# A change to a kernel

A Trainium2 kernel in raw Bass. Each change is traced through the code before it is run; then its result is given, and at the end why.

## The inputs

From the reference program:

~~~python
kernel_name = 'mk_dlrm_tower_d1_rec_r8_2c91ea'
~~~

The reference program's inputs, by name, type and shape:

~~~text
dense_ctx: float32 [1024, 16]
ids: int32 [1024, 32]
tbl_0: float32 [1250, 16]
tbl_1: float32 [125000, 16]
tbl_2: float32 [1000, 16]
tbl_3: float32 [125000, 16]
tbl_4: float32 [1000, 16]
tbl_5: float32 [12500, 16]
tbl_6: float32 [1250, 16]
tbl_7: float32 [1000, 16]
tbl_8: float32 [1000, 16]
tbl_9: float32 [125000, 16]
tbl_10: float32 [1000, 16]
tbl_11: float32 [1000, 16]
tbl_12: float32 [1250, 16]
tbl_13: float32 [125000, 16]
tbl_14: float32 [1000, 16]
tbl_15: float32 [12500, 16]
tbl_16: float32 [125000, 16]
tbl_17: float32 [1000, 16]
tbl_18: float32 [1250, 16]
tbl_19: float32 [125000, 16]
tbl_20: float32 [12500, 16]
tbl_21: float32 [1000, 16]
tbl_22: float32 [1250, 16]
tbl_23: float32 [12500, 16]
tbl_24: float32 [12500, 16]
tbl_25: float32 [125000, 16]
tbl_26: float32 [1000, 16]
tbl_27: float32 [1000, 16]
tbl_28: float32 [1000, 16]
tbl_29: float32 [1250, 16]
tbl_30: float32 [12500, 16]
tbl_31: float32 [12500, 16]
W_top1: float32 [208, 512]
b_top1: float32 [512]
W_top2: float32 [512, 256]
b_top2: float32 [256]
W_top3: float32 [256, 1]
L0_rec_W0: float32 [32, 32, 64]
L0_rec_W1: float32 [32, 64, 64]
L0_rec_W2: float32 [32, 64, 64]
~~~

## The kernel

This version passes the check below.

~~~python
import concourse.bass as bass
from concourse import mybir
from contextlib import ExitStack
COPIES = "CCCCDABDABDABDABCDABCDABCDABCD"
LIST_PARTS = ((0, 16, 0, 5, 3, 4), (0, 16, 1, 16, 4, 4), (0, 16, 0, 18, 4, 3), (0, 8, 1, 0, 1, 4), (8, 8, 1, 4, 3, 4))
LAYER0_TILES = (0, 1, 2, 3, 4)
MATES = 104
def field_of(copy):
    return 8 * "ABCD".index(COPIES[copy // 8]) + copy % 8
def cin_tower_kernel(nc, dense_t, ids, table, first_row, w_top1, b_top1, w_top2, b_top2, w_top3,
                     w0_in, w0_swapped_in, w1_in, w2_in, y_out):
    fp32, i32 = mybir.dt.float32, mybir.dt.int32
    ALU, ACT = mybir.AluOpType, mybir.ActivationFunctionType
    P = 128
    _, PERIODS, GATHERS = ids.shape
    FIELDS = len(first_row)
    EMB = table.shape[1]
    HID = w1_in.shape[2]
    CTX, BATCH = dense_t.shape
    TOP1, TOP2 = w_top1.shape[1], w_top2.shape[1]
    BT = BATCH // PERIODS
    HALF = 512
    PART = HALF // 2
    N = 2 * HALF
    DH = EMB // 2
    QUAD = P // FIELDS
    EMBS = 2
    TILES = FIELDS // QUAD
    STEPS = 2 * TILES
    UNITS = 2
    QUADS = TILES // UNITS
    SUBS = 2 * PERIODS
    L0 = len(LAYER0_TILES)
    RING0 = 5
    GROUPS = [(0, 4), (4, 4)]
    FIRST = [(0, 2), (2, 2), (4, 1), (5, 3)]
    BUFFERS = 3
    LISTS = 3
    RING = 5
    YV = 96
    LENGTH = 8 * len(COPIES)
    LAST = PERIODS - 1
    def streams(j):
        if j == 0:
            return [(1, 0), (1, 1)]
        if j == SUBS - 1:
            return [(2, j - 1), (2, j)]
        return [(1, j + 1), (2, j - 1)]
    def slot_of(layer, s):
        return max(s - 1, 0) if layer == 1 else min(s + 1, SUBS - 1)
    def vector_units(j):
        a, b = streams(j)
        if 1 <= j < SUBS - 1:
            a, b = b, a
        if j == 1:
            return [(*stream, half, u) for half in range(2) for stream in (a, b) for u in range(UNITS)]
        if j == SUBS - 1:
            return [(*stream, half, u) for stream in (a, b) for half in range(2) for u in range(UNITS)]
        return [(*stream, half, u) for half in range(2) for u in range(UNITS) for stream in (a, b)]
    MADE = [unit for j in range(SUBS) for unit in vector_units(j)]
    def made(layer, s, half, u):
        return MADE.index((layer, s, half, u)) + 1
    def pairs_of(j, half, u):
        return 2 * UNITS * j + UNITS * half + u + 1
    def taken(layer, s, half, u):
        j = slot_of(layer, s)
        return pairs_of(j, half, u) if j < SUBS - 1 else made(layer, s, half, u) - pairs_of(j, 0, 0) + 1
    FIELDS_AT = {(0, 3): 2}
    SUM0 = {}
    for q in range(3, PERIODS):
        FIELDS_AT[2 * q - 5, 3] = q
    for q in range(2, PERIODS):
        SUM0[2 * q - 2, 0] = [(k, q) for k in range(3)]
        SUM0[2 * q - 2, 1] = [(k, q) for k in range(3, L0)]
    STRETCH = GATHERS // 4
    def stretches(q):
        if q < 2:
            return [(0, GATHERS, 0)]
        if q == 2:
            return [(0, 9, 0), (9, 4, pairs_of(0, 0, 0)), (13, 3, pairs_of(0, 0, 1))]
        return [(0, 5, pairs_of(0, 1, 0)), (5, 5, pairs_of(0, 1, 1))]
    TOWER = [(0, 4), (4, 4), (8, 4), (12, 2), (14, 2)]
    TOWER_AT = {(11, 1): (0, 0), (13, 1): (0, 1), (15, 1): (0, 2), (17, 1): (0, 3),
                (19, 1): (1, 0), (21, 1): (1, 1), (23, 1): (1, 2), (25, 1): (1, 3),
                (27, 1): (2, 0), (29, 0): (2, 1), (29, 2): (2, 2), (30, 0): (2, 3),
                (30, 1): (3, 0)}
    def top1_stages(g):
        return 2 if TOWER[g][1] == 4 else 1
    def stages(g):
        return top1_stages(g) + 2
    def stages_before(g):
        return sum(stages(a) for a in range(g))
    def on_vector(q):
        return q < 2
    def made_before(q, k, vector):
        return sum(on_vector(a) == vector for a in range(q + 1) for b in range(L0) if (a, b) < (q, k))
    def slot(q, t):
        return q % BUFFERS * TILES + t
    def wait_for(eng, sem, value):
        if value > 0:
            eng.wait_ge(sem, value)
    with ExitStack() as ctx:
        def sb(name, shape, dt=fp32):
            return ctx.enter_context(nc.sbuf_tensor(name, shape, dt))
        def ps(name, shape):
            return ctx.enter_context(nc.psum_tensor(name, shape, fp32))
        def sem(name):
            return ctx.enter_context(nc.semaphore(name))
        w0 = sb("w0", [P, L0, HID])
        w1 = sb("w1", [P, STEPS, HID])
        w2 = sb("w2", [P, STEPS, HID])
        t1a = sb("t1a", [P, TOP1])
        t1b = sb("t1b", [HID + CTX, TOP1])
        t2 = sb("t2", [P, TOP1 // P, TOP2])
        t3 = sb("t3", [P, TOP2 // P])
        b1 = sb("b1", [P, TOP1 // P])
        b2 = sb("b2", [P, TOP2 // P])
        ident = sb("ident", [P, P])
        idx = sb("idx", [P, PERIODS, GATHERS], i32)
        emb = [sb(f"emb{n}", [P, GATHERS * EMB]) for n in range(EMBS)]
        rows = sb("rows", [P, BUFFERS * TILES, N])
        mates = sb("mates", [P, N])
        prod0 = sb("prod0", [P, RING0, N])
        prod = sb("prod", [P, RING, QUADS, HALF])
        base = prod0[:, 0, 0:GATHERS].bitcast(i32)
        zin12 = [sb(f"zin12{n}", [P, N]) for n in range(2)]
        zin3_field = sb("zin3_field", [HID + FIELDS, N])
        zin3, field = zin3_field[0:HID, :], zin3_field[HID:HID + FIELDS, :]
        za = sb("za", [P, BATCH])
        zb_yv = sb("zb_yv", [P, BATCH])
        zb, yv = zb_yv[0:HID + CTX, :], zb_yv[YV:YV + 1, :]
        h1 = sb("h1", [P, TOP1 // P, 4 * BT])
        h2 = sb("h2", [P, TOP2 // P, 4 * BT])
        w3_row, b2_row = mates[:, 0:TOP2], mates[0:1, TOP2:2 * TOP2]
        ones, y_last = mates[0:1, HALF:HALF + P], mates[:, HALF + P:HALF + P + 1]
        w0_swapped = h1[:, :, :].rearrange("p m b -> p (m b)")[:, 0:L0 * HID].rearrange("p (t k) -> p t k", k=HID)
        x1 = [ps(f"x1{n}", [P, HALF]) for n in "ab"]
        x2 = [ps(f"x2{n}", [P, HALF]) for n in "ab"]
        acc = [ps(f"acc{n}", [P, HALF]) for n in "ab"]
        acc0 = ps("acc0", [P, HALF])
        spread = ps("spread", [P, HALF])
        tower = spread
        top2_last, y_row = acc[1], x1[1][0:1, 0:P]
        field_dram = nc.dram_tensor("field_dram", [LISTS, LENGTH, N], fp32, kind="Internal").ap()
        s_w0, s_w0sum, s_w12 = sem("s_w0"), sem("s_w0sum"), sem("s_w12")
        s_top, s_ctx = sem("s_top"), sem("s_ctx")
        s_idx, s_base, s_at = sem("s_idx"), sem("s_base"), sem("s_at")
        s_ident0, s_ident = sem("s_ident0"), sem("s_ident")
        s_gather = [sem(f"s_gather{n}") for n in range(EMBS)]
        s_turned, s_field, s_listed = sem("s_turned"), sem("s_field"), sem("s_listed")
        s_mates = sem("s_mates")
        s_rows = [sem(f"s_rows{g}") for g in range(len(GROUPS))]
        s_first = [sem(f"s_first{t}") for t in range(len(FIRST))]
        s_prod0v, s_prod0p = sem("s_prod0v"), sem("s_prod0p")
        s_prod, s_used = sem("s_prod"), sem("s_used")
        s_l0 = sem("s_l0")
        s_x1 = [sem(f"s_x1{n}") for n in "ab"]
        s_x2 = [sem(f"s_x2{n}") for n in "ab"]
        s_z1, s_z2, s_z3 = sem("s_z1"), sem("s_z2"), sem("s_z3")
        s_eight, s_half12, s_half3 = sem("s_eight"), sem("s_half12"), sem("s_half3")
        s_za, s_zb = sem("s_za"), sem("s_zb")
        s_tower, s_act, s_y = sem("s_tower"), sem("s_act"), sem("s_y")
        s_wide, s_ones = sem("s_wide"), sem("s_ones")
        s_last1, s_last_h1, s_last2 = sem("s_last1"), sem("s_last_h1"), sem("s_last2")
        s_last3, s_last_row, s_last_y = sem("s_last3"), sem("s_last_row"), sem("s_last_y")
        def tower_cols(g):
            first, count = TOWER[g]
            return slice(first * BT, (first + count) * BT)
        def sums_alone(s):
            return acc0 if s % 2 else acc[1]
        def last_group(g):
            return g == len(TOWER) - 1
        def top1_sums(g, j):
            width = TOWER[g][1] * BT
            return (x1[0], acc[0], *x2)[j][:, 0:width] if last_group(g) else tower[:, j * width:(j + 1) * width]
        def x_of(layer, s):
            return x2 if (layer, s) == (1, 1) else x1 if layer == 1 or s == SUBS - 1 else x2
        block = ctx.enter_context(nc.Block())
        @block.sync
        def _(sp):
            def list_fields(q):
                sp.wait_ge(s_field, q + 1)
                if q >= LISTS:
                    sp.wait_ge(s_prod, made(1, 2 * (q - LISTS), 0, UNITS - 1))
                for j, count, half, first, step, times in LIST_PARTS:
                    to = bass.AP(field_dram.tensor, (q % LISTS * LENGTH + first * 8) * N,
                                 [[HALF, 2 * count], [step * 8 * N, times], [1, HALF]])
                    part = bass.AP(zin3_field[:, :].tensor, (HID + 2 * j) * N + half * HALF,
                                   [[N, 2 * count], [0, times], [1, HALF]])
                    sp.dma_start(to, part).then_inc(s_listed, 16)
                sp.wait_ge(s_listed, (q + 1) * len(LIST_PARTS) * 16)
            def mates_in(q):
                wait_for(sp, s_prod0v, made_before(q, 0, True))
                wait_for(sp, s_prod0p, made_before(q, 0, False))
                part = bass.AP(field_dram.tensor, (q % LISTS * LENGTH + MATES) * N, [[N, P], [1, N]])
                sp.dma_start(mates[:, :], part).then_inc(s_mates, 16)
            def spread_rows(q, t, count, done):
                part = bass.AP(field_dram.tensor, (q % LISTS * LENGTH + t) * N, [[N, P], [1, count * N]])
                to = slot(q, t)
                sp.dma_start(rows[:, to:to + count, :], part).then_inc(done, 16)
            def rows_in(q, g):
                t, count = GROUPS[g]
                if q >= BUFFERS:
                    sp.wait_ge(s_prod, made(2, 2 * (q - BUFFERS) + 1, 1, g))
                wait_for(sp, s_rows[g], (q - 1) * 16)
                spread_rows(q, t, count, s_rows[g])
            sp.dma_start(idx[:, :, :], ids).then_inc(s_idx, 16)
            sp.dma_start(w0[:, :, :], w0_in).then_inc(s_w0, 16)
            sp.dma_start(w0_swapped, w0_swapped_in).then_inc(s_w0, 16)
            for w, w_in in ((w1, w1_in), (w2, w2_in)):
                sp.dma_start(w[:, :, :], w_in).then_inc(s_w12, 16)
            sp.dma_start(t1a[:, :], w_top1[0:P, :]).then_inc(s_top, 16)
            sp.dma_start(t1b[:, :], w_top1[P:, :]).then_inc(s_top, 16)
            sp.dma_start(t2[:, :, :], w_top2.rearrange("(t p) n -> p t n", p=P)).then_inc(s_top, 16)
            sp.dma_start(t3[:, :], w_top3.rearrange("(t p) o -> p (t o)", p=P),
                         allow_slow_non_contiguous=True).then_inc(s_top, 16)
            sp.dma_start(b1[:, :], b_top1.rearrange("(t p) -> p t", p=P),
                         allow_slow_non_contiguous=True).then_inc(s_top, 16)
            sp.dma_start(b2[:, :], b_top2.rearrange("(t p) -> p t", p=P),
                         allow_slow_non_contiguous=True).then_inc(s_top, 16)
            sp.dma_start(zb[HID:HID + CTX, :], dense_t).then_inc(s_ctx, 16)
            list_fields(0)
            mates_in(0)
            for g, (t, count) in enumerate(FIRST):
                spread_rows(0, t, count, s_first[g])
            for q in range(1, PERIODS):
                list_fields(q)
                mates_in(q)
                for g in range(len(GROUPS)):
                    rows_in(q, g)
            sp.wait_ge(s_prod0p, (PERIODS - 2) * L0)
            sp.dma_start(w3_row, bass.AP(w_top3.tensor, w_top3.offset, [[0, P], [1, TOP2]])).then_inc(s_wide, 16)
            sp.dma_start(b2_row, b_top2.rearrange("(o n) -> o n", o=1)).then_inc(s_wide, 16)
            for g in range(len(TOWER)):
                if last_group(g):
                    sp.wait_ge(s_last_y, 1)
                else:
                    sp.wait_ge(s_act, stages_before(g + 1))
                sp.dma_start(y_out[tower_cols(g), :].rearrange("b o -> o b"), yv[:, tower_cols(g)]).then_inc(s_y, 16)
            sp.wait_ge(s_y, len(TOWER) * 16)
        @block.gpsimd
        def _(pool):
            nc.gpsimd.memset(ident[:, :], 0.0).then_inc(s_ident0, 1)
            pool.wait_ge(s_ident0, 1)
            nc.gpsimd.affine_select(out=ident[:, :], in_=ident[:, :], compare_op=ALU.not_equal, fill=1.0,
                                    base=0, pattern=[[-1, P]], channel_multiplier=1).then_inc(s_ident, 1)
            def gather(q, first, count):
                if q >= PERIODS:
                    return
                if first == 0:
                    wait_for(pool, s_turned, q - EMBS + 1)
                for j in range(first, first + count):
                    pool.indirect_dma_start(
                        out=emb[q % EMBS][:, j * EMB:(j + 1) * EMB], out_offset=None, in_=table,
                        in_offset=bass.IndirectOffsetOnAxis(ap=idx[:, q, j:j + 1], axis=0)
                    ).then_inc(s_gather[q % EMBS], 16)
            def gather_early(q):
                for first, count, pairs in stretches(q):
                    wait_for(pool, s_used, pairs)
                    gather(q, first, count)
            def product0(q, k):
                t = LAYER0_TILES[k]
                if k == 0:
                    pool.wait_ge(s_mates, (q + 1) * 16)
                for g, (start, _) in enumerate(GROUPS):
                    if t == start:
                        pool.wait_ge(s_rows[g], q * 16)
                wait_for(pool, s_l0, q * L0 + k - RING0 + 1)
                nc.gpsimd.tensor_tensor(prod0[:, (q * L0 + k) % RING0, :], rows[:, slot(q, t), :], mates[:, :],
                                        ALU.mult).then_inc(s_prod0p, 1)
            def add_halves(z, n, done):
                by_d = z.rearrange("k (b d) -> k b d", d=EMB)
                nc.gpsimd.tensor_tensor(by_d[:, :, 0:DH], by_d[:, :, 0:DH], by_d[:, :, DH:EMB], ALU.add).then_inc(s_eight, 1)
                pool.wait_ge(s_eight, n)
                nc.gpsimd.tensor_tensor(by_d[:, :, 0:QUAD], by_d[:, :, 0:QUAD], by_d[:, :, QUAD:DH], ALU.add).then_inc(done, 1)
            def halve12(p):
                pool.wait_ge(s_z1, p + 1)
                pool.wait_ge(s_z2, 2 * p + 2)
                add_halves(zin12[p % 2][:, :], 2 * p + 1, s_half12)
            def halve3(p):
                pool.wait_ge(s_z3, 2 * p + 2)
                add_halves(zin3, 2 * p + 2, s_half3)
            pool.wait_ge(s_at, 1)
            gather_early(0)
            pool.wait_ge(s_turned, 1)
            gather_early(1)
            pool.wait_ge(s_l0, L0)
            gather_early(2)
            gather_early(3)
            halve12(0)
            gather(3, 10, 2)
            for q in range(2, PERIODS):
                gather(q + 1, 3 * STRETCH, STRETCH)
                for k in range(3):
                    product0(q, k)
                gather(q + 2, 0, STRETCH)
                for k in range(3, L0):
                    product0(q, k)
                gather(q + 2, STRETCH, STRETCH)
                if q > 2:
                    halve12(q - 2)
                gather(q + 2, 2 * STRETCH, STRETCH)
                halve3(q - 2)
            pool.wait_ge(s_prod0p, (PERIODS - 2) * L0)
            nc.gpsimd.memset(ones, 1.0).then_inc(s_ones, 1)
            halve12(LAST - 1)
            halve3(LAST - 1)
            halve12(LAST)
        @block.vector
        def _(dve):
            for f, row in enumerate(first_row):
                part = slice(f // GATHERS * BT, (f // GATHERS + 1) * BT)
                last = nc.vector.memset(base[part, f % GATHERS:f % GATHERS + 1], row)
            last.then_inc(s_base, 1)
            dve.wait_ge(s_base, 1)
            dve.wait_ge(s_idx, 16)
            base_row = base.rearrange("q (o j) -> q o j", o=1).to_broadcast([P, PERIODS, GATHERS])
            nc.vector.tensor_tensor(idx[:, :, :], idx[:, :, :], base_row, ALU.add).then_inc(s_at, 1)
            dve.wait_ge(s_w0, 32)
            nc.vector.tensor_tensor(w0[:, :, :], w0[:, :, :], w0_swapped, ALU.add).then_inc(s_w0sum, 1)
            def rows_wait(q, t):
                if q == 0:
                    for g, (start, _) in enumerate(FIRST):
                        if t == start:
                            dve.wait_ge(s_first[g], 16)
                else:
                    for g, (start, _) in enumerate(GROUPS):
                        if t == start:
                            dve.wait_ge(s_rows[g], q * 16)
            def product0(q, k):
                t = LAYER0_TILES[k]
                if k == 0:
                    dve.wait_ge(s_mates, (q + 1) * 16)
                rows_wait(q, t)
                wait_for(dve, s_l0, q * L0 + k - RING0 + 1)
                nc.vector.tensor_tensor(prod0[:, (q * L0 + k) % RING0, :], rows[:, slot(q, t), :], mates[:, :],
                                        ALU.mult).then_inc(s_prod0v, 1)
            def outer(layer, s, half, u):
                n = made(layer, s, half, u) - 1
                q, c = s // 2, s % 2
                if (layer, half, c) == (1, 0, 0):
                    for t in range(QUADS * u, QUADS * (u + 1)):
                        rows_wait(q, t)
                if u == 0:
                    dve.wait_ge((s_x1 if layer == 1 else s_x2)[half], s + 1)
                if n >= RING:
                    dve.wait_ge(s_used, taken(*MADE[n - RING]))
                at = slot(q, QUADS * u)
                xs = x_of(layer, s)[half][:, :].rearrange("q (o n) -> q o n", o=1).to_broadcast([P, QUADS, HALF])
                nc.vector.tensor_tensor(prod[:, n % RING, :, :], rows[:, at:at + QUADS, c * HALF:(c + 1) * HALF], xs,
                                        ALU.mult).then_inc(s_prod, 1)
            def sum_d(to, z, count, done):
                nc.vector.tensor_reduce(to, z[:, :].rearrange("k (b d) -> k b d", d=EMB)[:, :, 0:count],
                                        mybir.AxisListType.X, ALU.add).then_inc(done, 1)
            def sum12(p):
                dve.wait_ge(s_half12, p + 1)
                sum_d(za[:, p * BT:(p + 1) * BT], zin12[p % 2], QUAD, s_za)
            def sum3(p):
                if p < LAST:
                    dve.wait_ge(s_half3, p + 1)
                else:
                    dve.wait_ge(s_z3, 2 * p + 2)
                sum_d(zb[0:HID, p * BT:(p + 1) * BT], zin3, QUAD if p < LAST else EMB, s_zb)
            for k in range(L0):
                product0(0, k)
            for j in range(SUBS):
                for i, unit in enumerate(vector_units(j)):
                    outer(*unit)
                    if j % 2 == 1:
                        if i == 2 and j > 1:
                            sum12(j // 2 - 1)
                        if i == 5 and j == SUBS - 1:
                            sum12(LAST)
                        if i == 6 and j > 1:
                            sum3(j // 2 - 1)
                if j == 0:
                    for k in range(L0):
                        product0(1, k)
            sum3(LAST)
            dve.wait_ge(s_wide, 32)
            dve.wait_ge(s_last2, 1)
            nc.vector.scalar_tensor_tensor(w3_row, top2_last[:, 0:TOP2], 0.0, w3_row, ALU.max, ALU.mult,
                                           accum_out=y_last).then_inc(s_last3, 1)
        @block.tensor
        def _(pe):
            def turn_fields(q, towers):
                wait_for(pe, s_field, q)
                wait_for(pe, s_act, towers)
                pe.wait_ge(s_gather[q % EMBS], (q // EMBS + 1) * GATHERS * 16)
                by_d = emb[q % EMBS][:, :].rearrange("b (n d) -> b d n", d=DH)
                for d in range(DH):
                    part = slice(d % QUAD * FIELDS, (d % QUAD + 1) * FIELDS)
                    mm = nc.tensor.matmul(spread[part, d // QUAD * P:(d // QUAD + 1) * P], by_d[:, d, :], ident[:, :],
                                          start=True, stop=True)
                mm.then_inc(s_turned, 1)
            def contract(to, w, operand, first, last):
                for c in range(2):
                    mm = nc.tensor.matmul(to[c * HID:(c + 1) * HID, :], w, operand[:, c * HALF:(c + 1) * HALF],
                                          start=first, stop=last)
                return mm
            def layer0(k, q):
                if on_vector(q):
                    pe.wait_ge(s_prod0v, made_before(q, k, True) + 1)
                else:
                    pe.wait_ge(s_prod0p, made_before(q, k, False) + 1)
                if k == 0:
                    wait_for(pe, s_x1[1], 2 * q)
                    wait_for(pe, s_z1, q)
                contract(acc0, w0[:, k, :], prod0[:, (q * L0 + k) % RING0, :], k == 0, k == L0 - 1).then_inc(s_l0, 1)
            def outer(j, half, u):
                units = [(*stream, half, u) for stream in streams(j)]
                pe.wait_ge(s_prod, max(made(*unit) for unit in units))
                if (half, u) == (0, 0) and j >= 2:
                    pe.wait_ge(s_x2[1], j)
                for i in range(QUADS):
                    step = half * TILES + QUADS * u + i
                    for side, (layer, s, _, _) in enumerate(units):
                        mm = nc.tensor.matmul(acc[j % 2][side * HID:(side + 1) * HID, :],
                                              (w1 if layer == 1 else w2)[:, step, :],
                                              prod[:, (made(layer, s, half, u) - 1) % RING, i, :],
                                              start=(step == 0), stop=(step == STEPS - 1))
                mm.then_inc(s_used, 1)
            def outer_alone(s, half, u):
                n = made(2, s, half, u) - 1
                pe.wait_ge(s_prod, n + 1)
                if (half, u) == (0, 0):
                    if s % 2 == 0:
                        pe.wait_ge(s_x2[1], SUBS - 1)
                    else:
                        pe.wait_ge(s_z1, PERIODS)
                for i in range(QUADS):
                    step = half * TILES + QUADS * u + i
                    for c in range(2):
                        mm = nc.tensor.matmul(sums_alone(s)[c * HID:(c + 1) * HID, 0:PART],
                                              w2[:, step, :], prod[:, n % RING, i, c * PART:(c + 1) * PART],
                                              start=(step == 0), stop=(step == STEPS - 1))
                mm.then_inc(s_used, 1)
            def tower_step(g, stage, fields):
                first, count = TOWER[g]
                width = count * BT
                cols = tower_cols(g)
                parts = TOP1 // P // top1_stages(g)
                wait_for(pe, s_act, stages_before(g) + stage)
                pe.wait_ge(s_field, fields)
                if stage < top1_stages(g):
                    m = [slice((parts * stage + j) * P, (parts * stage + j + 1) * P) for j in range(parts)]
                    pe.wait_ge(s_za, first + count)
                    pe.wait_ge(s_zb, first + count)
                    for j in range(parts):
                        nc.tensor.matmul(top1_sums(g, j), t1a[:, m[j]], za[:, cols], start=True, stop=False)
                        mm = nc.tensor.matmul(top1_sums(g, j), t1b[:, m[j]], zb[:, cols], start=False, stop=True)
                elif stage == top1_stages(g):
                    for j in range(TOP2 // P):
                        for k in range(TOP1 // P):
                            mm = nc.tensor.matmul(tower[:, j * width:(j + 1) * width], t2[:, k, j * P:(j + 1) * P],
                                                  h1[:, k, 0:width], start=(k == 0), stop=(k == TOP1 // P - 1))
                else:
                    for k in range(TOP2 // P):
                        mm = nc.tensor.matmul(tower[0:1, 0:width], t3[:, k:k + 1], h2[:, k, 0:width],
                                              start=(k == 0), stop=(k == TOP2 // P - 1))
                mm.then_inc(s_tower, 1)
            def last_tower(g, fields):
                first, count = TOWER[g]
                cols = tower_cols(g)
                m = [slice(j * P, (j + 1) * P) for j in range(TOP1 // P)]
                pe.wait_ge(s_za, first + count)
                pe.wait_ge(s_z2, SUBS)
                pe.wait_ge(s_z3, SUBS - 2)
                for j in range(TOP1 // P):
                    nc.tensor.matmul(top1_sums(g, j), t1a[:, m[j]], za[:, cols], start=True, stop=False)
                tower_step(g - 1, 1, fields)
                pe.wait_ge(s_zb, first + count)
                for j in range(TOP1 // P):
                    nc.tensor.matmul(top1_sums(g, j), t1b[:, m[j]], zb[:, cols], start=False,
                                     stop=True).then_inc(s_last1, 1)
                pe.wait_ge(s_z3, SUBS - 1)
                pe.wait_ge(s_wide, 32)
                pe.wait_ge(s_ones, 1)
                nc.tensor.matmul(top2_last[:, 0:TOP2], ones, b2_row, start=True, stop=False)
                for k in range(TOP1 // P):
                    pe.wait_ge(s_last_h1, k + 1)
                    mm = nc.tensor.matmul(top2_last[:, 0:TOP2], h1[:, k, 0:count * BT], t2[:, k, :], start=False,
                                          stop=(k == TOP1 // P - 1))
                mm.then_inc(s_last2, 1)
                tower_step(g - 1, 2, fields)
                pe.wait_ge(s_last3, 1)
                nc.tensor.matmul(y_row, y_last, ident[:, :], start=True, stop=True).then_inc(s_last_row, 1)
            pe.wait_ge(s_ident, 1)
            turn_fields(0, 0)
            pe.wait_ge(s_w0sum, 1)
            for k in range(L0):
                layer0(k, 0)
            turn_fields(1, 0)
            pe.wait_ge(s_w12, 32)
            pe.wait_ge(s_top, 6 * 16)
            pe.wait_ge(s_ctx, 16)
            towers, turned = 0, 2
            for j in range(SUBS):
                for i in range(2 * UNITS if j < SUBS - 1 else 4 * UNITS):
                    if j < SUBS - 1:
                        outer(j, i // UNITS, i % UNITS)
                    else:
                        outer_alone(*vector_units(j)[i][1:])
                    if (j, i) == (0, 2 * UNITS - 1):
                        for k in range(L0):
                            layer0(k, 1)
                    if (j, i) in TOWER_AT:
                        g, stage = TOWER_AT[j, i]
                        tower_step(g, stage, turned)
                        towers += 1
                    if (j, i) in FIELDS_AT:
                        turn_fields(FIELDS_AT[j, i], towers)
                        turned += 1
                    for k, q in SUM0.get((j, i), []):
                        layer0(k, q)
            last_tower(len(TOWER) - 1, turned)
        @block.scalar
        def _(act):
            def fields_out(q):
                act.wait_ge(s_turned, q + 1)
                wait_for(act, s_listed, q * len(LIST_PARTS) * 16)
                by_d = field[:, :].rearrange("n (f g d b) -> n d g f b", f=2, g=DH // QUAD, b=BT)
                turned = spread[:, 0:2 * P].rearrange("q (g f b) -> q g f b", f=2, b=BT)
                for d in range(QUAD):
                    last = nc.scalar.activation(by_d[:, d, :, :, :], turned[d * FIELDS:(d + 1) * FIELDS, :, :, :], ACT.Copy)
                last.then_inc(s_field, 1)
            def relu_twice(to, src, done):
                for h in range(2):
                    last = nc.scalar.activation(to[h * HID:(h + 1) * HID, :], src, ACT.Relu)
                last.then_inc(done, 1)
            def relu_changed_over(to, src, done):
                for block in range(P // FIELDS):
                    of = (block + 1) % 2 * FIELDS
                    last = nc.scalar.activation(to[block * FIELDS:(block + 1) * FIELDS, :], src[of:of + FIELDS, :],
                                                ACT.Relu)
                last.then_inc(done, 1)
            def relu_by_d(to, src, c, count):
                by_d = to.rearrange("k (b d) -> k d b", d=EMB)
                return nc.scalar.activation(by_d[:, c * count:(c + 1) * count, :], src.rearrange("k (d b) -> k d b", b=BT),
                                            ACT.Relu)
            def layer0_of(s):
                return acc0[s % 2 * HID:(s % 2 + 1) * HID, :]
            def stream_of(layer, s):
                j = slot_of(layer, s)
                side = streams(j).index((layer, s))
                return acc[j % 2][side * HID:(side + 1) * HID, :]
            def input1(s, half):
                if s >= 2:
                    act.wait_ge(s_prod, made(1, 0 if s == 2 else s - 1, half, UNITS - 1))
                if half == 0:
                    act.wait_ge(s_l0, (s // 2 + 1) * L0)
                    relu_twice(x_of(1, s)[0], layer0_of(s), s_x1[0])
                else:
                    relu_changed_over(x_of(1, s)[1], layer0_of(s), s_x1[1])
            def input2(s, half):
                act.wait_ge(s_used, taken(1, s, 1, UNITS - 1))
                last = (1, 1) if s == 0 else (1, s) if s == SUBS - 1 else (2, s - 1)
                act.wait_ge(s_prod, made(*last, half, UNITS - 1))
                if half == 0:
                    relu_twice(x_of(2, s)[0], stream_of(1, s), s_x2[0])
                else:
                    relu_changed_over(x_of(2, s)[1], stream_of(1, s), s_x2[1])
            def z1(q):
                if q >= 2:
                    act.wait_ge(s_za, q - 1)
                for c in range(2):
                    last = relu_by_d(zin12[q % 2][0:HID, :], layer0_of(2 * q + c), c, DH)
                last.then_inc(s_z1, 1)
            def z2(s):
                act.wait_ge(s_used, taken(1, s, 1, UNITS - 1))
                relu_by_d(zin12[s // 2 % 2][HID:P, :], stream_of(1, s), s % 2, DH).then_inc(s_z2, 1)
            def z3(s):
                act.wait_ge(s_used, taken(2, s, 1, UNITS - 1))
                wait_for(act, s_zb, s // 2)
                if slot_of(2, s) < SUBS - 1:
                    last = relu_by_d(zin3, stream_of(2, s), s % 2, DH)
                else:
                    for c in range(2):
                        last = relu_by_d(zin3, sums_alone(s)[c * HID:(c + 1) * HID, 0:PART], s % 2 * 2 + c, DH // 2)
                last.then_inc(s_z3, 1)
            def tower_step(g, stage):
                width = TOWER[g][1] * BT
                parts = TOP1 // P // top1_stages(g)
                act.wait_ge(s_tower, stages_before(g) + stage + 1)
                if stage < top1_stages(g):
                    for j in range(parts):
                        m = parts * stage + j
                        done = nc.scalar.activation(h1[:, m, 0:width], top1_sums(g, j), ACT.Relu,
                                                    bias=b1[:, m:m + 1])
                elif stage == top1_stages(g):
                    for j in range(TOP2 // P):
                        done = nc.scalar.activation(h2[:, j, 0:width], tower[:, j * width:(j + 1) * width], ACT.Relu,
                                                    bias=b2[:, j:j + 1])
                else:
                    done = nc.scalar.activation(yv[:, tower_cols(g)], tower[0:1, 0:width], ACT.Copy)
                done.then_inc(s_act, 1)
            fields_out(0)
            input1(0, 0)
            input1(1, 0)
            fields_out(1)
            input1(0, 1)
            input1(1, 1)
            z1(0)
            act.wait_ge(s_top, 6 * 16)
            input2(0, 0)
            input2(0, 1)
            input1(2, 0)
            fields_out(2)
            input1(2, 1)
            z1(1)
            z2(0)
            z2(1)
            for j in range(1, SUBS):
                if j >= 2:
                    input2(j - 1, 1)
                    if j < SUBS - 1:
                        input1(j + 1, 1)
                    if j == SUBS - 1:
                        input2(j, 0)
                        input2(j, 1)
                    z2(j)
                    z3(j - 2)
                    if (j - 1, 3) in FIELDS_AT:
                        fields_out(FIELDS_AT[j - 1, 3])
                    if j % 2 == 1 and j < SUBS - 1:
                        z1(j // 2 + 1)
                if j < SUBS - 1:
                    input2(j, 0)
                if j < SUBS - 2:
                    input1(j + 2, 0)
                for i in range(4 * UNITS):
                    if (j, i) in TOWER_AT:
                        tower_step(*TOWER_AT[j, i])
            z3(SUBS - 2)
            z3(SUBS - 1)
            tower_step(len(TOWER) - 2, 1)
            for j in range(TOP1 // P):
                act.wait_ge(s_last1, j + 1)
                nc.scalar.activation(h1[:, j, 0:TOWER[-1][1] * BT], top1_sums(len(TOWER) - 1, j), ACT.Relu,
                                     bias=b1[:, j:j + 1]).then_inc(s_last_h1, 1)
            tower_step(len(TOWER) - 2, 2)
            act.wait_ge(s_last_row, 1)
            nc.scalar.activation(yv[:, tower_cols(len(TOWER) - 1)], y_row, ACT.Copy).then_inc(s_last_y, 1)
def kernel(**inputs):
    import numpy as np
    import concourse.bacc as bacc
    from concourse.bass_utils import run_bass_kernel_spmd
    nc = bacc.Bacc("TRN2", target_bir_lowering=False, num_devices=1)
    given = dict(inputs)
    given["dense_t"] = np.asarray(given.pop("dense_ctx")).T
    fields = np.asarray(given["ids"]).shape[1]
    tables = [np.asarray(given.pop(f"tbl_{f}")) for f in range(fields)]
    given["table"] = np.concatenate(tables)
    first_row = [sum(len(t) for t in tables[:f]) for f in range(fields)]
    given["ids"] = np.asarray(given["ids"]).reshape(16, 64, 2, 16).transpose(2, 1, 0, 3).reshape(128, 16, 16)
    p, s = np.arange(128)[:, None], np.arange(16)[None, :]
    m = np.array([[field_of(a + t) for t in range(8)] for a in range(128)])
    h = p % 32 + 32 * ((p // 32 + s // 8) % 2)
    for name in ("L0_rec_W1", "L0_rec_W2"):
        given[name] = np.asarray(given[name])[np.tile(m, 2), h]
    w0 = np.asarray(given.pop("L0_rec_W0"))
    given["w0"], given["w0_swapped"] = np.zeros((2, 128, len(LAYER0_TILES), w0.shape[2]), w0.dtype)
    seen = set()
    for k, tile in enumerate(LAYER0_TILES):
        for q in range(128):
            a, b = field_of(q + MATES), m[q, tile]
            if (a, b) not in seen:
                given["w0"][q, k] = w0[a, b]
                if a != b:
                    given["w0_swapped"][q, k] = w0[b, a]
                seen |= {(a, b), (b, a)}
    assert len(seen) == w0.shape[0] * w0.shape[1]
    arrays, aps = {}, {}
    for name, value in given.items():
        a = np.ascontiguousarray(value)
        arrays[f"in_{name}"] = a
        aps[name] = nc.dram_tensor(f"in_{name}", a.shape, mybir.dt.from_np(a.dtype), kind="ExternalInput").ap()
    batch = inputs["ids"].shape[0]
    y = nc.dram_tensor("out_y", (batch, 1), mybir.dt.float32, kind="ExternalOutput").ap()
    cin_tower_kernel(nc, aps["dense_t"], aps["ids"], aps["table"], first_row,
                     aps["W_top1"], aps["b_top1"], aps["W_top2"], aps["b_top2"], aps["W_top3"],
                     aps["w0"], aps["w0_swapped"], aps["L0_rec_W1"], aps["L0_rec_W2"], y)
    return run_bass_kernel_spmd(nc, [arrays], core_ids=[0]).results[0]["out_y"]
~~~

## The check

Each version is built for the chip and then run in the instruction-level simulator with its race detector on. The run must end, and the outputs must be finite and agree with the reference within bounds. A version can fail by a data race, a semaphore race, a deadlock, NaN or inf, wrong values, a read of memory that it has not written, or a refusal by the build. The simulator fills memory that was never written with NaN and refuses most reads of bytes that still belong to an earlier tile.

## Change 1, to the kernel above

~~~diff
--- before.py
+++ after.py
@@ -37,7 +37,7 @@
     BUFFERS = 3
     LISTS = 3
     RING = 5
-    YV = 96
+    YV, FIELD = 96, 96
     LENGTH = 8 * len(COPIES)
     LAST = PERIODS - 1
     def streams(j):
@@ -79,6 +79,7 @@
         if q == 2:
             return [(0, 9, 0), (9, 4, pairs_of(0, 0, 0)), (13, 3, pairs_of(0, 0, 1))]
         return [(0, 5, pairs_of(0, 1, 0)), (5, 5, pairs_of(0, 1, 1))]
+    Y_FIRST = 13
     TOWER = [(0, 4), (4, 4), (8, 4), (12, 2), (14, 2)]
     TOWER_AT = {(11, 1): (0, 0), (13, 1): (0, 1), (15, 1): (0, 2), (17, 1): (0, 3),
                 (19, 1): (1, 0), (21, 1): (1, 1), (23, 1): (1, 2), (25, 1): (1, 3),
@@ -110,7 +111,8 @@
         w1 = sb("w1", [P, STEPS, HID])
         w2 = sb("w2", [P, STEPS, HID])
         t1a = sb("t1a", [P, TOP1])
-        t1b = sb("t1b", [HID + CTX, TOP1])
+        t1b_yv = sb("t1b_yv", [P, TOP1])
+        t1b, yv = t1b_yv[0:HID + CTX, :], t1b_yv[YV:YV + 1, :]
         t2 = sb("t2", [P, TOP1 // P, TOP2])
         t3 = sb("t3", [P, TOP2 // P])
         b1 = sb("b1", [P, TOP1 // P])
@@ -124,11 +126,11 @@
         prod = sb("prod", [P, RING, QUADS, HALF])
         base = prod0[:, 0, 0:GATHERS].bitcast(i32)
         zin12 = [sb(f"zin12{n}", [P, N]) for n in range(2)]
-        zin3_field = sb("zin3_field", [HID + FIELDS, N])
-        zin3, field = zin3_field[0:HID, :], zin3_field[HID:HID + FIELDS, :]
+        zin3 = sb("zin3", [P, N])
         za = sb("za", [P, BATCH])
-        zb_yv = sb("zb_yv", [P, BATCH])
-        zb, yv = zb_yv[0:HID + CTX, :], zb_yv[YV:YV + 1, :]
+        zb_field = sb("zb_field", [P, N])
+        zb, field = zb_field[0:HID + CTX, :], zb_field[FIELD:FIELD + FIELDS, :]
+        zc = [sb(f"zc{n}", [P, BT]) for n in range(2)]
         h1 = sb("h1", [P, TOP1 // P, 4 * BT])
         h2 = sb("h2", [P, TOP2 // P, 4 * BT])
         w3_row, b2_row = mates[:, 0:TOP2], mates[0:1, TOP2:2 * TOP2]
@@ -158,7 +160,7 @@
         s_x2 = [sem(f"s_x2{n}") for n in "ab"]
         s_z1, s_z2, s_z3 = sem("s_z1"), sem("s_z2"), sem("s_z3")
         s_eight, s_half12, s_half3 = sem("s_eight"), sem("s_half12"), sem("s_half3")
-        s_za, s_zb = sem("s_za"), sem("s_zb")
+        s_za, s_zb, s_zc = sem("s_za"), sem("s_zb"), sem("s_zc")
         s_tower, s_act, s_y = sem("s_tower"), sem("s_act"), sem("s_y")
         s_wide, s_ones = sem("s_wide"), sem("s_ones")
         s_last1, s_last_h1, s_last2 = sem("s_last1"), sem("s_last_h1"), sem("s_last2")
@@ -166,6 +168,12 @@
         def tower_cols(g):
             first, count = TOWER[g]
             return slice(first * BT, (first + count) * BT)
+        def y_of(g):
+            at = tower_cols(g).start % TOP1
+            return yv[:, at:at + TOWER[g][1] * BT]
+        def third(p):
+            upper = p % 2 if p < LAST - 1 else LAST - p
+            return slice(upper * HID, (upper + 1) * HID)
         def sums_alone(s):
             return acc0 if s % 2 else acc[1]
         def last_group(g):
@@ -185,7 +193,7 @@
                 for j, count, half, first, step, times in LIST_PARTS:
                     to = bass.AP(field_dram.tensor, (q % LISTS * LENGTH + first * 8) * N,
                                  [[HALF, 2 * count], [step * 8 * N, times], [1, HALF]])
-                    part = bass.AP(zin3_field[:, :].tensor, (HID + 2 * j) * N + half * HALF,
+                    part = bass.AP(zb_field[:, :].tensor, (FIELD + 2 * j) * N + half * HALF,
                                    [[N, 2 * count], [0, times], [1, HALF]])
                     sp.dma_start(to, part).then_inc(s_listed, 16)
                 sp.wait_ge(s_listed, (q + 1) * len(LIST_PARTS) * 16)
@@ -204,6 +212,12 @@
                     sp.wait_ge(s_prod, made(2, 2 * (q - BUFFERS) + 1, 1, g))
                 wait_for(sp, s_rows[g], (q - 1) * 16)
                 spread_rows(q, t, count, s_rows[g])
+            def y_send(g):
+                if last_group(g):
+                    sp.wait_ge(s_last_y, 1)
+                else:
+                    sp.wait_ge(s_act, stages_before(g + 1))
+                sp.dma_start(y_out[tower_cols(g), :].rearrange("b o -> o b"), y_of(g)).then_inc(s_y, 16)
             sp.dma_start(idx[:, :, :], ids).then_inc(s_idx, 16)
             sp.dma_start(w0[:, :, :], w0_in).then_inc(s_w0, 16)
             sp.dma_start(w0_swapped, w0_swapped_in).then_inc(s_w0, 16)
@@ -228,15 +242,16 @@
                 mates_in(q)
                 for g in range(len(GROUPS)):
                     rows_in(q, g)
+                if q == Y_FIRST:
+                    y_send(0)
+                    sp.wait_ge(s_y, 16)
             sp.wait_ge(s_prod0p, (PERIODS - 2) * L0)
             sp.dma_start(w3_row, bass.AP(w_top3.tensor, w_top3.offset, [[0, P], [1, TOP2]])).then_inc(s_wide, 16)
             sp.dma_start(b2_row, b_top2.rearrange("(o n) -> o n", o=1)).then_inc(s_wide, 16)
-            for g in range(len(TOWER)):
-                if last_group(g):
-                    sp.wait_ge(s_last_y, 1)
-                else:
-                    sp.wait_ge(s_act, stages_before(g + 1))
-                sp.dma_start(y_out[tower_cols(g), :].rearrange("b o -> o b"), yv[:, tower_cols(g)]).then_inc(s_y, 16)
+            y_send(1)
+            sp.wait_ge(s_y, 32)
+            for g in range(2, len(TOWER)):
+                y_send(g)
             sp.wait_ge(s_y, len(TOWER) * 16)
         @block.gpsimd
         def _(pool):
@@ -276,10 +291,14 @@
             def halve12(p):
                 pool.wait_ge(s_z1, p + 1)
                 pool.wait_ge(s_z2, 2 * p + 2)
-                add_halves(zin12[p % 2][:, :], 2 * p + 1, s_half12)
+                add_halves(zin12[p % 2][:, :], p + p // 2 + 1, s_half12)
             def halve3(p):
                 pool.wait_ge(s_z3, 2 * p + 2)
-                add_halves(zin3, 2 * p + 2, s_half3)
+                if p == LAST - 1:
+                    pool.wait_ge(s_half12, PERIODS)
+                    add_halves(zin3[third(p), :], PERIODS + p // 2 + 1, s_half3)
+                else:
+                    add_halves(zin3[:, :], p + p // 2 + 2, s_half3)
             pool.wait_ge(s_at, 1)
             gather_early(0)
             pool.wait_ge(s_turned, 1)
@@ -289,23 +308,26 @@
             gather_early(3)
             halve12(0)
             gather(3, 10, 2)
+            gather(3, 3 * STRETCH, STRETCH)
             for q in range(2, PERIODS):
-                gather(q + 1, 3 * STRETCH, STRETCH)
-                for k in range(3):
-                    product0(q, k)
+                product0(q, 0)
+                product0(q, 1)
                 gather(q + 2, 0, STRETCH)
-                for k in range(3, L0):
-                    product0(q, k)
+                product0(q, 2)
                 gather(q + 2, STRETCH, STRETCH)
+                product0(q, 3)
+                product0(q, 4)
+                gather(q + 2, 2 * STRETCH, STRETCH)
                 if q > 2:
                     halve12(q - 2)
-                gather(q + 2, 2 * STRETCH, STRETCH)
-                halve3(q - 2)
+                gather(q + 2, 3 * STRETCH, STRETCH)
+                if q % 2 == 1:
+                    halve3(q - 2)
+            halve12(LAST - 1)
             pool.wait_ge(s_prod0p, (PERIODS - 2) * L0)
             nc.gpsimd.memset(ones, 1.0).then_inc(s_ones, 1)
-            halve12(LAST - 1)
+            halve12(LAST)
             halve3(LAST - 1)
-            halve12(LAST)
         @block.vector
         def _(dve):
             for f, row in enumerate(first_row):
@@ -350,17 +372,23 @@
                 nc.vector.tensor_tensor(prod[:, n % RING, :, :], rows[:, at:at + QUADS, c * HALF:(c + 1) * HALF], xs,
                                         ALU.mult).then_inc(s_prod, 1)
             def sum_d(to, z, count, done):
-                nc.vector.tensor_reduce(to, z[:, :].rearrange("k (b d) -> k b d", d=EMB)[:, :, 0:count],
+                nc.vector.tensor_reduce(to[:, :], z[:, :].rearrange("k (b d) -> k b d", d=EMB)[:, :, 0:count],
                                         mybir.AxisListType.X, ALU.add).then_inc(done, 1)
             def sum12(p):
                 dve.wait_ge(s_half12, p + 1)
                 sum_d(za[:, p * BT:(p + 1) * BT], zin12[p % 2], QUAD, s_za)
             def sum3(p):
                 if p < LAST:
-                    dve.wait_ge(s_half3, p + 1)
+                    dve.wait_ge(s_half3, (p + 1) // 2 if p < LAST - 1 else PERIODS // 2)
+                if p < LAST - 1:
+                    wait_for(dve, s_zb, p - 3)
+                    sum_d(zc[p // 2 % 2], zin3, QUAD, s_zc)
+                elif p == LAST - 1:
+                    wait_for(dve, s_zb, p - 2)
+                    sum_d(zc[p // 2 % 2][third(p), :], zin3[third(p), :], QUAD, s_zc)
                 else:
                     dve.wait_ge(s_z3, 2 * p + 2)
-                sum_d(zb[0:HID, p * BT:(p + 1) * BT], zin3, QUAD if p < LAST else EMB, s_zb)
+                    sum_d(zb[0:HID, p * BT:(p + 1) * BT], zin3[third(p), :], EMB, s_zb)
             for k in range(L0):
                 product0(0, k)
             for j in range(SUBS):
@@ -371,7 +399,7 @@
                             sum12(j // 2 - 1)
                         if i == 5 and j == SUBS - 1:
                             sum12(LAST)
-                        if i == 6 and j > 1:
+                        if i == 6 and j > 1 and (j % 4 == 1 or j == SUBS - 1):
                             sum3(j // 2 - 1)
                 if j == 0:
                     for k in range(L0):
@@ -571,17 +599,24 @@
                 relu_by_d(zin12[s // 2 % 2][HID:P, :], stream_of(1, s), s % 2, DH).then_inc(s_z2, 1)
             def z3(s):
                 act.wait_ge(s_used, taken(2, s, 1, UNITS - 1))
-                wait_for(act, s_zb, s // 2)
+                wait_for(act, s_zc, s // 4)
                 if slot_of(2, s) < SUBS - 1:
-                    last = relu_by_d(zin3, stream_of(2, s), s % 2, DH)
+                    last = relu_by_d(zin3[third(s // 2), :], stream_of(2, s), s % 2, DH)
                 else:
                     for c in range(2):
-                        last = relu_by_d(zin3, sums_alone(s)[c * HID:(c + 1) * HID, 0:PART], s % 2 * 2 + c, DH // 2)
+                        last = relu_by_d(zin3[third(s // 2), :], sums_alone(s)[c * HID:(c + 1) * HID, 0:PART], s % 2 * 2 + c, DH // 2)
                 last.then_inc(s_z3, 1)
+            def zb_out(periods):
+                act.wait_ge(s_zc, periods[-1] // 2 + 1)
+                for p in periods:
+                    nc.scalar.activation(zb[0:HID, p * BT:(p + 1) * BT], zc[p // 2 % 2][third(p), :],
+                                         ACT.Copy).then_inc(s_zb, 1)
             def tower_step(g, stage):
                 width = TOWER[g][1] * BT
                 parts = TOP1 // P // top1_stages(g)
                 act.wait_ge(s_tower, stages_before(g) + stage + 1)
+                if stage == stages(g) - 1 and g >= 2:
+                    act.wait_ge(s_y, 16 if g == 2 else 32)
                 if stage < top1_stages(g):
                     for j in range(parts):
                         m = parts * stage + j
@@ -592,7 +627,7 @@
                         done = nc.scalar.activation(h2[:, j, 0:width], tower[:, j * width:(j + 1) * width], ACT.Relu,
                                                     bias=b2[:, j:j + 1])
                 else:
-                    done = nc.scalar.activation(yv[:, tower_cols(g)], tower[0:1, 0:width], ACT.Copy)
+                    done = nc.scalar.activation(y_of(g), tower[0:1, 0:width], ACT.Copy)
                 done.then_inc(s_act, 1)
             fields_out(0)
             input1(0, 0)
@@ -620,6 +655,8 @@
                         input2(j, 1)
                     z2(j)
                     z3(j - 2)
+                    if j % 4 == 2 and j > 2:
+                        zb_out([j // 2 - 3, j // 2 - 2])
                     if (j - 1, 3) in FIELDS_AT:
                         fields_out(FIELDS_AT[j - 1, 3])
                     if j % 2 == 1 and j < SUBS - 1:
@@ -632,6 +669,7 @@
                     if (j, i) in TOWER_AT:
                         tower_step(*TOWER_AT[j, i])
             z3(SUBS - 2)
+            zb_out([LAST - 1])
             z3(SUBS - 1)
             tower_step(len(TOWER) - 2, 1)
             for j in range(TOP1 // P):
@@ -640,7 +678,7 @@
                                      bias=b1[:, j:j + 1]).then_inc(s_last_h1, 1)
             tower_step(len(TOWER) - 2, 2)
             act.wait_ge(s_last_row, 1)
-            nc.scalar.activation(yv[:, tower_cols(len(TOWER) - 1)], y_row, ACT.Copy).then_inc(s_last_y, 1)
+            nc.scalar.activation(y_of(len(TOWER) - 1), y_row, ACT.Copy).then_inc(s_last_y, 1)
 def kernel(**inputs):
     import numpy as np
     import concourse.bacc as bacc
~~~

### Trace

1. Hunks in order.
- `FIELD = 96` and `Y_FIRST = 13` are added.
- `yv` becomes row 96 of `t1b_yv` (TOP1 columns). `zin3` grows to 128 partitions. `field` moves to rows 96 to 127 of `zb_field`. Two `zc` tiles and `s_zc` are new.
- `y_of` wraps the columns modulo TOP1, and `third(p)` picks a half of `zin3`.
- SP: the list source moves, `y_send(0)` goes inside the loop, and `y_send(1)` gets a wait.
- Pool: gathers and products are reordered, the `s_eight` numbers change, `halve3` runs for odd periods and for 14, and the tail is reordered.
- DVE: `sum3` writes `zc`, on fewer trips.
- ACT: `z3` waits on `s_zc`, `zb_out` copies `zc` to `zb`, and y writes wait on `s_y`.

2. Sizes. The host reshapes give PERIODS 16, BT 64, FIELDS 32 and BATCH 1024; QUAD and the tower widths imply EMB 16, HID 64 and TOP1 512, with TOP2 at most 256. SUBS is 32. The old `yv` at row 96 sat beside `zb[0:HID+CTX]`, so HID+CTX is at most 96. Hence `zb` and `field` share `zb_field` without overlap, and so do `t1b` and `yv`. N equals BATCH, so the columns fit too.

3. Space in bytes per partition: w0 1280, w1 and w2 8192, t1a and t1b 4096, t2 4096, t3/b1/b2 32, ident 512, idx 1024, emb 2048, rows 98304, mates 4096, prod0 20480, prod 40960, zin12 8192, zin3, za and zb_field 12288, zc 512, h1 4096, h2 2048. The sum is 212256. The Trainium skill's SBUF page gives about 208 KiB usable, which is 212992. It fits by a few hundred bytes, and padding of the three tiny tiles costs less than 100.

4. Is `yv` overwritten before it is sent? Columns: g0 0:256, g1 256:512, g2 0:256, g3 256:384, g4 384:512. The g2 write follows `act.wait_ge(s_y, 16 if g == 2 else 32)`. SP sends g0, waits for 16, and sends g1 only later, so 16 means g0 has landed. g3 waits for 32, and SP issues nothing beyond g1 before its own `sp.wait_ge(s_y, 32)`. g4's ACT write has no wait, but it follows g3's on the same queue. The counts are unambiguous.

5. Can those waits hang? `y_send(0)` at q=13 needs `s_act` 4, from tower stage (0,3) at j=17. `rows_in(13)` already waited for slot 22. ACT needs `s_y` 16 at j=30, after SP passes q=13. `y_send(1)` needs `s_prod0p` 70 and `s_act` 8 (j=25). ACT's wait for 32 is in the tail, and nothing that SP needs there lies behind it.

6. `s_eight` numbering, in Pool order: halve12(0) 1; q=3: halve12(1) 2, halve3(1) 1+0+2=3; q=4: halve12(2) 4; q=5: 5, halve3(3) 6; q=15: halve12(13) 20, halve3(13) 21; tail: halve12(14) 22, halve12(15) 23, halve3(14) 16+7+1=24. Each call adds one, so every wait names its own first add. `s_half3` reaches 1 for p=1, 7 for 13 and 8 for 14; `sum3` waits for (p+1)//2, and for 8 at 14. These match.

7. Halves of `zin3`. For p up to 13, even periods are lower and odd ones upper; 14 is upper and 15 lower. halve3(1) waits for `s_z3` 4, so both halves hold data. z3(4) waits for `s_zc` 1, given by sum3(1) after it read all 128 rows. z3(24) waits for 6, from sum3(11). z3(28) and z3(30) wait for 7, from sum3(13). z3(30) and z3(31) write rows 0:64 while halve3(14) and sum3(14) use 64:128. The partitions are disjoint.

8. Is `zc` reused early? sum3(5) writes slot 0 again after `s_zb` 2, meaning periods 0 and 1 are copied. sum3(13) waits for 10 and sum3(14) for 12; slot 1 last held 10 and 11, so 12 copies cover them. `zb_out` at j=6 takes [0,1] with `s_zc` 1, and at j=30 takes [12,13] with `s_zc` 7. The tail takes [14] with 8. All fifteen periods are copied once, and sum3(15) writes the last block directly.

9. `s_zb` is now raised by ACT 15 times and by DVE once. Could DVE's increment come early and stand in for an ACT one? sum3(15) waits for `s_z3` 32, which z3(31) gives, and z3(31) follows `zb_out([LAST - 1])` on ACT. The PSUM page calls the ScalarE queue strict FIFO, so ACT's fifteenth completes first. PE's waits for 4, 8, 12 and 14 therefore see only ACT's increments, and 16 needs all.

10. Circular waits mid-run. At j=5, DVE sum3(1) waits for halve3(1), which needs z3(3) on ACT j=5. That ACT trip needs `s_used` of slot 4 and products of slot 4, all earlier. Before halve3(1) Pool needs `s_turned` 4 for gather(5), from PE (1,3), and the q=3 products, whose `s_l0` comes from PE (2,1). At j=9, sum3(3) needs z3(7) on ACT j=9; the same shape holds. PE's tower (11,1) needs `s_zb` 4 from ACT j=10, which rests on DVE j=9. Tower (30,1) needs 14 from ACT j=30, resting on DVE j=29.

11. Tail. DVE j=31 does sum12(14) at i=2, sum12(15) at i=5, sum3(14) at i=6. Pool does halve12(14), `ones`, halve12(15), halve3(14): the same order. halve12(15) needs z2(31), which ACT issues in j=31 before z3(30). z3(30) needs stream (2,30), the first four units, made before any of DVE's late waits except sum12(14). sum12(14) needs z2(29) and, through Pool's order, z3(27), both from ACT j=29. Then `zb_out([14])` waits for sum3(14), and z3(31) follows. PE's `last_tower` needs `s_zb` 16 after that. No cycle.

12. Gathers. List 3 gets 0:10, then 10:12, then 12:16 before the loop. List q+2 gets four stretches in trip q, and `first == 0` waits for `s_turned`. turn_fields(5) at (5,3) finds all 16, issued before halve3(1). Trips 14 and 15 return without issuing.

13. Operands. `to[:, :]` and `z[:, :]` work on tiles and slices alike. Pool's partial add uses rows 64:128 on both sides. ACT copies rows 64:128 to 0:64 in SBUF, the same kind of shift as `relu_twice`. The list DMA source steps whole rows in dim 0 only, from row 96, with at most 32 rows.

14. Weighing: no fault is found in slots, counts or cycles. The riskiest new access is DVE's direct write of the last `zb` block sharing `s_zb` with ACT; `dve.wait_ge(s_z3, 2 * p + 2)` closes it. The tight space sum is the remaining doubt. The forecast is a pass.

Verdict before the run: it passes the check (chance of passing: 87 in 100).

### Result

The version passed the check. It also gave the right result on a Trainium2 chip.

## Why change 1 passed

A near version failed with a data race:

~~~text
RaceCondition: Single-core race (core 0)
READ(zin3) without proper synchronization with prior op WRITE(zin3) which is Pool instruction #118, but this READ is only synchronized with Pool instructions through #112.
Prior Instruction I-680 :  PL TensorTensor wait:S[s_z3]>=4 out=[dt.float32@zin3_set:[[1024, 128], [16, 64], [1, 8]]] in=[dt.float32@zin3_set:[[1024, 128], [16, 64], [1, 8]], dt.float32@zin3_set+8:[[1024, 128], [16, 64], [1, 8]]] op=AluOpType.add  update:S[s_eight]++1
[cut]
~~~

From that version to this one:

~~~diff
--- before.py
+++ after.py
@@ -292,13 +292,12 @@
                 pool.wait_ge(s_z1, p + 1)
                 pool.wait_ge(s_z2, 2 * p + 2)
-                add_halves(zin12[p % 2][:, :], eights12(p), s_half12)
+                add_halves(zin12[p % 2][:, :], p + p // 2 + 1, s_half12)
             def halve3(p):
                 pool.wait_ge(s_z3, 2 * p + 2)
                 if p == LAST - 1:
+                    pool.wait_ge(s_half12, PERIODS)
                     add_halves(zin3[third(p), :], PERIODS + p // 2 + 1, s_half3)
                 else:
-                    add_halves(zin3[:, :], p + p // 2 + 1, s_half3)
-            def eights12(p):
-                return p + 1 + p // 2
+                    add_halves(zin3[:, :], p + p // 2 + 2, s_half3)
             pool.wait_ge(s_at, 1)
             gather_early(0)
~~~

Each halving on Pool is two adds. The second reads what the first wrote, and only `pool.wait_ge(s_eight, n)` stands between them, so `n` must be the first add's own position in the count. This change drops seven of the fifteen `halve3` calls, so the numbering is rebuilt. By the code, `halve12(1)` is 2 and `halve3(1)` is 1+0+2=3; `halve12(13)` and `halve3(13)` are 20 and 21; the tail gives 22, 23 and 24. No number is used twice.

The near version had `p + p // 2 + 1` in the common branch of `halve3`, the same value as in `halve12(p)`. For p=1 that is 2, already reached by the first add of `halve12(1)`, so the wait is met at once. The message fits: I-680 waits `s_z3` >= 4, writes `zin3` and raises `s_eight`, which is the first add of `halve3(1)`. The entry of the unsynchronised read is cut, but by the code it is the second add: the next reader of `zin3` after that add, `sum3(1)` on DVE, waits for `s_half3`, which that second add raises. The `+ 2` line removes this.

The rule, from the message, is that a Pool read of bytes that an earlier Pool instruction wrote needs a wait or an explicit drain that covers that write. The GPSIMD page demands such a wait for partitions that a different core wrote; here both adds start at the same partition. The near version's effect on a chip is not run. The added `pool.wait_ge(s_half12, PERIODS)` is not what the message tests.

The trace in hindsight. The forecast was right. Step 6 decided it: it listed the order of Pool's first adds and matched every `s_eight` wait, which is the count that the near version got wrong. Step 14 named the shared `s_zb` as the riskiest place, while the near run points to `s_eight`; both were traced to closing lines. Step 3's total of 212256 bytes recounts, but TOP1 and TOP2 were inferred and its padding figure was a guess; the build settles that the tiles fit. The clean run also settles, for the simulator, the `zc` reuse, the wrapped `yv` columns and the tail order, and the chip run gave the right result.

To carry over. When calls that share one counting semaphore are removed or reordered, recount every wait in issue order and check that each number is reached only by the add it must wait for, not by an earlier call's.
